# A change to a kernel

A Trainium2 kernel in Tile for eight cores. Each change is traced through the code before it is run; then its result is given, and at the end why.

## The inputs

From the reference program:

~~~python
kernel_name = 'mk_hybrid_d1_jaxref_r8_0cd0e3'
~~~

The reference program's inputs, by name, type and shape, before any split over the cores:

~~~text
L0_attn_a_x: bfloat16 [4, 512, 128]
L0_attn_a_proj_w: bfloat16 [2, 128, 512]
L0_attn_a_proj_b: bfloat16 [2, 512]
L0_attn_a_reto_w: bfloat16 [2, 128, 128]
L0_attn_a_reto_b: bfloat16 [2, 128]
L0_attn_a_ln1_g: bfloat16 [2, 128]
L0_attn_a_ln1_b: bfloat16 [2, 128]
L0_attn_a_ln2_g: bfloat16 [2, 128]
L0_attn_a_ln2_b: bfloat16 [2, 128]
L0_attn_a_ffn1_w: bfloat16 [2, 128, 512]
L0_attn_a_ffn1_b: bfloat16 [2, 512]
L0_attn_a_ffn2_w: bfloat16 [2, 512, 128]
L0_attn_a_ffn2_b: bfloat16 [2, 128]
L0_attn_a_lnf_g: bfloat16 [128]
L0_attn_a_lnf_b: bfloat16 [128]
L0_attn_b_Wq: bfloat16 [16, 128, 8]
L0_attn_b_Wk: bfloat16 [16, 128, 8]
L0_attn_b_Wv: bfloat16 [16, 128, 8]
L0_attn_b_Wo: bfloat16 [128, 128]
L0_attn_b_bo: bfloat16 [128]
L0_ffn_gate_w: bfloat16 [128, 8]
L0_ffn_w1: bfloat16 [8, 128, 512]
L0_ffn_w3: bfloat16 [8, 128, 512]
L0_ffn_w2: bfloat16 [8, 512, 128]
~~~

## The kernel

This version passes the check below.

~~~python
from contextlib import ExitStack
import numpy as np
import ml_dtypes
from concourse import mybir
import concourse.bass as bass
AF = mybir.ActivationFunctionType
ALU = mybir.AluOpType
AX = mybir.AxisListType
F32 = mybir.dt.float32
BF = mybir.dt.bfloat16
HF = mybir.dt.float16
NEG = -1e30
EPS = 1e-5
def input_shard_spec():
    return {"L0_attn_a_x": (("core_a", "core_b"), None, None)}
def _tables():
    gamma = np.float32(1.0) - np.float32(2.0) ** (-5.0 - np.arange(16, dtype=np.float32))
    g = np.repeat(gamma.astype(np.float64), 8)
    hd = np.arange(128)
    r = np.arange(128)
    var = ((hd[:, None] % 32) // 8 == np.arange(4)[None, :]).astype(np.float64)
    block = (hd[:, None] // 8 == hd[None, :] // 8).astype(np.float64)
    ident = np.eye(128)
    tri = (r[None, :] >= r[:, None]).astype(np.float64)
    onesexp = np.broadcast_to((np.arange(32)[None, :] // 8 == np.arange(4)[:, None]).astype(np.float64).reshape(1, 128), (128, 128))
    causal_n = np.where(r[None, :] <= r[:, None], 0.0, NEG)
    cb = np.concatenate([onesexp, ident, causal_n, causal_n.T], axis=1)
    tq = g[:, None] ** r[None, :]
    tk = (g[:, None] ** -r[None, :].astype(float))[:, None, :] * var[:, :, None]
    tkl = g[None, :] ** (128.0 - r[:, None])
    ch = np.concatenate([ident, tq, tk.reshape(128, 512), tkl, tri, block], axis=1)
    pf, ck = [], []
    for half in (0, 1):
        one = np.ones(128)
        co = np.stack([one * half, g**128, one if half == 0 else g**256, one * half], 1)
        ck.append((tkl[:, None, :] * co.T[None, :, :]).reshape(128, 512))
        aug = np.zeros((128, 5))
        aug[9::32, 0] = -60000.0
        aug[10::32, 1] = -60000.0
        aug[8::32, 2:5] = 1.0
        aug[9::32, 3] = 60000.0 * (half == 0)
        aug[10::32, 4] = 60000.0 * (half == 0)
        pf.append(np.concatenate([co, aug], axis=1))
    return cb.astype(ml_dtypes.bfloat16), ch.astype(np.float16), np.stack(pf).astype(np.float32), np.stack(ck).astype(np.float16)
def kernel(tc, ins, outs):
    nc = tc.nc
    V, S, T, G, SP = nc.vector, nc.scalar, nc.tensor, nc.gpsimd, nc.sync
    out = outs[0]
    I = {k.replace("L0_attn_a_", "a_").replace("L0_attn_b_", "b_").replace("L0_ffn_", "f_"): v for k, v in ins.items()}
    cb_np, ch_np, pf_np, ck_np = _tables()
    cb_d, ch_d, pf_d = nc.inline_tensor(cb_np, "cb"), nc.inline_tensor(ch_np, "ch"), nc.inline_tensor(pf_np, "pf")
    ck_d = nc.inline_tensor(ck_np, "ck")
    pid = nc.partition_id()
    half = pid % 2
    peer = (pid // 2) * 2 + (1 - half)
    groups = [list(range(8))]
    with (
        tc.sbuf_pool(name="const", bufs=1) as cp,
        tc.sbuf_pool(name="work", bufs=2) as wp,
    ):
        P = {}
        def pools(nbig, nsm, nacc, fp=True, np1=0):
            es = ExitStack()
            if nbig:
                P["big"] = es.enter_context(tc.psum_pool(name="pbig", bufs=nbig))
            if np1:
                P["p1"] = es.enter_context(tc.psum_pool(name="pp1", bufs=np1))
            P["sm"] = es.enter_context(tc.psum_pool(name="psm", bufs=nsm))
            if nacc:
                P["acc"] = es.enter_context(tc.psum_pool(name="pacc", bufs=nacc))
            P["fp"] = None
            if fp:
                pr = es.enter_context(tc.psum_pool(name="pres", bufs=1))
                P["res"] = pr.tile([128, 512], F32, name="res", tag="res")[:, 0:256]
            return es
        def big():
            return P["big"].tile([128, 1024], F32, name="big", tag="big")
        def small(dt=F32, pool="sm"):
            return P[pool].tile([128, 512], dt, name="sm", tag=pool)
        def smallb():
            return small(BF)
        def smallh():
            return small(HF)
        es = pools(2, 3, 0)
        def load(shape, dt, src, name, eng=SP):
            t = cp.tile(shape, dt, name=name)
            eng.dma_start(out=t[:], in_=src)
            return t
        brow = cp.tile([128, 2, 512], BF, name="brow")
        b1r = cp.tile([128, 2, 512], BF, name="b1r")
        V.memset(brow[:], 0.0)
        V.memset(b1r[:], 0.0)
        x0 = cp.tile([128, 4, 128], BF, name="x0")
        xd = I["a_x"][0].rearrange("(c p) d -> p c d", p=128)
        offs = [half, 1 - half, half + 2, 3 - half]
        SP.dma_start(out=x0[:, 0:2, :], in_=xd[:, 0:2, :])
        S.dma_start(out=x0[:, 2:4, :], in_=xd[:, 2:4, :])
        S.preload_act_table(AF.Gelu)
        ch0 = load([128, 256], HF, ch_d[:, 0:256], "ch0")
        ch = load([128, ch_np.shape[1] - 256], HF, ch_d[:, 256:], "cht")
        vec = cp.tile([12, 128], BF, name="vec")
        S.dma_start(out=vec[0:2, :], in_=I["a_ln1_g"][:, :])
        S.dma_start(out=vec[2:4, :], in_=I["a_ln1_b"][:, :])
        G.dma_start(out=vec[4:12, :], in_=I["a_proj_b"][:, :].rearrange("l (c d) -> (l c) d", c=4))
        pw = cp.tile([128, 2, 512], BF, name="pw")
        SP.dma_start(out=pw[:, 0, :], in_=I["a_proj_w"][0])
        SP.dma_start(out=brow[0:1], in_=I["a_proj_b"][:, :].unsqueeze(0))
        ck = load([128, 512], HF, ck_d[bass.ds(half, 1), :, :].rearrange("o p f -> p (o f)"), "ckt")
        pf = load([128, pf_np.shape[2]], F32, pf_d[bass.ds(half, 1), :, :].rearrange("o p f -> p (o f)"), "pft")
        rw = load([128, 2, 128], BF, I["a_reto_w"][:, :, :].rearrange("l d f -> d l f"), "rw")
        rows = cp.tile([128, 2, 128], BF, name="rows")
        rrow = load([1, 2, 128], BF, I["a_reto_b"][:, :].unsqueeze(0), "rrow")
        rr0 = load([128, 128], BF, I["a_reto_b"][0].unsqueeze(0).broadcast_to([128, 128]), "rr0")
        vec2 = cp.tile([4, 128], BF, name="vec2")
        SP.dma_start(out=vec2[0:2, :], in_=I["a_ln2_g"][:, :])
        SP.dma_start(out=vec2[2:4, :], in_=I["a_ln2_b"][:, :])
        SP.dma_start(out=b1r[0:1], in_=I["a_ffn1_b"][:, :].unsqueeze(0))
        f1 = cp.tile([128, 2, 512], BF, name="f1")
        SP.dma_start(out=f1[:, 0, :], in_=I["a_ffn1_w"][0])
        f2 = cp.tile([128, 2, 4, 128], BF, name="f2")
        SP.dma_start(out=f2[:, 0], in_=I["a_ffn2_w"][0].rearrange("(p c) d -> p c d", c=4))
        frow = load([1, 2, 128], BF, I["a_ffn2_b"][:, :].unsqueeze(0), "frow")
        SP.dma_start(out=pw[:, 1, :], in_=I["a_proj_w"][1])
        SP.dma_start(out=f1[:, 1, :], in_=I["a_ffn1_w"][1])
        SP.dma_start(out=f2[:, 1], in_=I["a_ffn2_w"][1].rearrange("(p c) d -> p c d", c=4))
        SP.dma_start(out=rows[:, 0, :], in_=I["a_lnf_g"][:].unsqueeze(0).broadcast_to([128, 128]))
        SP.dma_start(out=rows[:, 1, :], in_=I["a_lnf_b"][:].unsqueeze(0).broadcast_to([128, 128]))
        lnf = rows
        gwb = load([128, 8], BF, I["f_gate_w"][:, :], "gwb")
        cb = load(list(cb_np.shape), BF, cb_d[:, :], "cbt")
        w1 = load([128, 8, 512], BF, I["f_w1"][:, :, :].rearrange("e d f -> d e f"), "w1")
        w3 = load([128, 8, 512], BF, I["f_w3"][:, :, :].rearrange("e d f -> d e f"), "w3")
        w2 = load([128, 8, 4, 128], BF, I["f_w2"][:, :, :].rearrange("e (p c) d -> p e c d", c=4), "w2")
        wqkv = cp.tile([128, 3, 16, 8], BF, name="wqkv")
        for k, nm in enumerate(("b_Wq", "b_Wk", "b_Wv")):
            SP.dma_start(out=wqkv[:, k, :, :], in_=I[nm][:, :, :].rearrange("h d k -> d h k"))
        wo = load([128, 128], BF, I["b_Wo"][:, :], "wo")
        bo = load([128, 128], BF, I["b_bo"][:].unsqueeze(0).broadcast_to([128, 128]), "bo")
        onesexp = cb[:, 0:128].rearrange("p (i c) -> p i c", i=4)
        identb, mN, mT = cb[:, 128:256], cb[:, 256:384], cb[:, 384:512]
        ident, tq = ch0[:, 0:128], ch0[:, 128:256]
        tk = ch[:, 0:512].rearrange("p (i n) -> p i n", i=4)
        tkl, tri, block = ch[:, 512:640], ch[:, 640:768], ch[:, 768:896]
        co = lambda c: pf[:, c:c + 1]
        aug = lambda c: pf[:, 4 + c:5 + c]
        def fill(n):
            p = small()
            for _ in range(n):
                T.matmul(p[:, 0:256], lhsT=ident, rhs=ch0[:], start=True, stop=True)
        def table(func, dep):
            tt = wp.tile([128, 1], F32, name="tbl", tag="tbl")
            S.activation(tt[:], dep, func, scale=0.0)
        id32 = cp.tile([128, 128], F32, name="id32")
        ones = cp.tile([128, 256], HF, name="ones")
        G.memset(ones[:], 0.0)
        G.memset(ones[0:1, :], 1.0)
        mhalf = cp.tile([128, 4], F32, name="mhalf")
        G.memset(mhalf[:], -0.5)
        vT = cp.tile([128, 16], F32, name="vT")
        hb = cp.tile([128, 2], F32, name="hb")
        vxr = cp.tile([128, 2, 2, 544], HF, name="vxr")
        V.memset(vxr[:, 0], 0.0)
        sink = cp.tile([128, 4], F32, name="sink")
        sinka = cp.tile([128, 8], F32, name="sinka")
        for o in offs:
            V.memset(sink[:, bass.ds(o, 1)], 0.0)
        S.copy(sinka[:, bass.ds(peer, 1)], ones[:, 0:1])
        sinkp = cp.tile([128, 4], F32, name="sinkp")
        for o in offs[::2]:
            G.memset(sinkp[:, bass.ds(o, 1)], 0.0)
        vxa = cp.tile([128, 4, 544], HF, name="vxa")
        nmx = cp.tile([128, 2, 4, 128], HF, name="nmx")
        wx = cp.tile([128, 2, 4, 128], BF, name="wx")
        def diag(v):
            return v.rearrange("p (i x) -> p i x", x=136)[:, :, 0:128].rearrange("p i (j c) -> p i j c", c=32)[:, :, :, 0:8]
        def heads(v):
            return v.rearrange("p (j i d) -> p i j d", i=4, d=8)
        ET = mybir.EngineType
        def stats(x, n, tag, sel=None):
            st = wp.tile([128, n, 6], F32, name="st" + tag, tag="st")
            mv = wp.tile([128, n, 2], F32, name="mv" + tag, tag="mv")
            for t in range(n):
                V.bn_stats(st[:, t, :], x[:, t, :])
            for t in range(n):
                V.bn_aggr(mv[:, t, :], st[:, t, :] if sel is None else sel(st, t))
            return mv
        def rsqrt(mv, n, tag, mul=None, add=EPS):
            ve = wp.tile([128, n], F32, name="ve" + tag, tag="ve")
            if mul is None:
                V.tensor_scalar(ve[:], mv, add, None, ALU.add)
            else:
                V.tensor_scalar(ve[:], mv, mul, add, ALU.mult, ALU.add)
            rs = wp.tile([128, n], F32, name="rs" + tag, tag="rs")
            G.tensor_tensor(rs[:], ve[:], mhalf[:, 0:n], ALU.pow)
            return rs
        def center(x, mv, rs, n, tag, fine=False, sel=lambda x, t: x[:, t, :], then=None):
            xc = wp.tile([128, n, 128], HF, name="xc" + tag, tag="xc%d" % n)
            dg = wp.tile([128, n, 128], HF, name="dg" + tag, tag="dg%d" % n)
            for t in range(n):
                V.tensor_scalar(xc[:, t, :], sel(x, t), mv[:, t, 0:1], None, ALU.subtract)
            if fine:
                xl = wp.tile([128, n, 128], HF, name="xl" + tag, tag="xl%d" % n)
                for t in range(n):
                    V.scalar_tensor_tensor(xl[:, t, :], x[:, t, :], mv[:, t, 0:1], xc[:, t, :], ALU.subtract, ALU.subtract)
            if then:
                then()
            ps = [small(), small()]
            for t in range(n):
                d = ps[t % 2][:, t // 2 * 128:t // 2 * 128 + 128]
                V.tensor_scalar(dg[:, t, :], ident, rs[:, t:t + 1], None, ALU.mult)
                T.matmul(d, lhsT=xc[:, t, :], rhs=dg[:, t, :], start=True, stop=not fine)
                if fine:
                    T.matmul(d, lhsT=xl[:, t, :], rhs=dg[:, t, :], start=False, stop=True)
            return ps
        def ln_T(x, n, tag, fine=False):
            mv = stats(x, n, tag)
            return center(x, mv, rsqrt(mv[:, :, 1], n, tag), n, tag, fine)
        def bias_row(r):
            T.matmul(P["res"][:], lhsT=ones[0:1, 0:128], rhs=r.unsqueeze(1).broadcast_to([1, 2, 128]), start=False, stop=False, skip_group_check=True)
        def two(p):
            return p[:, 0:256].rearrange("p (t c) -> p t c", t=2)
        def affine(dst, ps, g_, b_):
            V.tensor_scalar(dst[0], ps[0], g_, b_, ALU.mult, ALU.add)
            S.activation(dst[1], ps[1], AF.Identity, bias=b_, scale=g_)
        xs = cp.tile([128, 2, 128], F32, name="xs")
        ubuf = cp.tile([128, 2, 128], HF, name="ubuf")
        uall = cp.tile([128, 8, 256], HF, name="uall")
        def retention(l, src):
            nt = 4 if l == 0 else 2
            own = [0, 2] if l == 0 else [0, 1]
            pbias = lambda c: vT[:, 4 + 4 * l + c:5 + 4 * l + c]
            xr = wp.tile([128, 2, 128], F32, name="xr", tag="xr")
            xT = wp.tile([128, nt, 128], HF, name="xT%d" % l)
            kvs = [0, 1, 3] if l == 0 else [0, 1]
            kvw = 256 if l == 0 else 512
            def kvbias():
                ks = [big()] + ([small()] if l == 0 else [])
                for u in range(len(kvs)):
                    T.matmul(kvp(ks, u)[:, 0:256], lhsT=ones[:, 0:128], rhs=brow[:, l, 128:384], start=(l == 1 or u % 2 == 0), stop=False, skip_group_check=True)
                if l == 0:
                    T.matmul(ks[1][:, 384:512], lhsT=ones[:, 0:128], rhs=brow[:, l, 256:384], start=False, stop=False, skip_group_check=True)
                return ks
            def kvp(ks, u):
                if l == 1:
                    return ks[0][:, u * 512:u * 512 + 256]
                return ks[u // 2][:, u % 2 * 256:u % 2 * 256 + 256]
            if l == 0:
                sel = lambda x, t: x[:, bass.ds(offs[t], 1), :].rearrange("p o f -> p (o f)")
                def vecs():
                    vt = small()
                    T.matmul(vt[:, 0:12], lhsT=vec[:], rhs=ident[0:12, 0:12], start=True, stop=True)
                    S.copy(vT[:, 0:12], vt[:, 0:12])
                    S.copy(id32[:], ident)
                    S.mul(hb[:], vT[:, 4:12].rearrange("p (l c) -> p l c", l=2)[:, :, 3], 0.5)
                mv = stats(x0, 4, "0", sel)
                rs00 = rsqrt(mv[:, :, 1], 4, "00", 1.0 + EPS, EPS * EPS)
                fill(8)
                ps = center(x0, mv, rs00, 4, "0", sel=sel, then=vecs)
                pk = kvbias()
                rs = rsqrt(mv[:, 0::2, 1], 2, "01")
                affine([xT[:, 0::2, :], xT[:, 1::2, :]], [two(p) for p in ps], vT[:, l:l + 1], vT[:, 2 + l:3 + l])
                for t in range(2):
                    G.tensor_copy(xs[:, t, :], sel(x0, 2 * t))
                for t in range(2):
                    G.tensor_scalar(xr[:, t, :], xs[:, t, :], mv[:, 2 * t, 0:1], rs[:, t:t + 1], ALU.subtract, ALU.mult)
                G.tensor_tensor(xr[:], xr[:], rr0[:].unsqueeze(1).broadcast_to([128, 2, 128]), ALU.add)
            else:
                pk = kvbias()
                fill(7)
                ps = ln_T(src, 2, "a1")
                fill(3)
                affine([xT[:, 0, :], xT[:, 1, :]], [p[:, 0:128] for p in ps], vT[:, l:l + 1], vT[:, 2 + l:3 + l])
            xo_ap = xT[:, 0::2, :] if l == 0 else xT[:]
            kn = wp.tile([128, 4, 128], HF, name="kn", tag="kn")
            vn = wp.tile([128, 3, 128], HF, name="vn", tag="vn")
            vx = vxr[:, l]
            qk = small()
            kx = wp.tile([128, 4, 2, 128], HF, name="kx")
            qT = wp.tile([128, 2, 128], HF, name="qT")
            scT = wp.tile([128, 2, 4, 4, 128], HF, name="scT")
            xob = wp.tile([128, 256], HF, name="xob")
            th = wp.tile([128, 256], HF, name="th")
            gt = wp.tile([128, 256], HF, name="gt")
            sR = wp.tile([128, 4, 128], HF, name="sR", tag="sR")
            res = P["res"]
            def kxe(t):
                V.scalar_tensor_tensor(kx[:, :, t, :], qk[:, 256 + t * 128:384 + t * 128].unsqueeze(1).broadcast_to([128, 4, 128]), pbias(1), tk, ALU.add, ALU.mult)
            def qeva():
                V.scalar_tensor_tensor(qT[:], two(qk), pbias(0), tq.unsqueeze(1).broadcast_to([128, 2, 128]), ALU.add, ALU.mult)
            def kv(u):
                return kvp(pk, u)[:, 0:128]
            def vv(u):
                return kvp(pk, u)[:, 128:256]
            def kvmm():
                for u, t in enumerate(kvs):
                    T.matmul(kvp(pk, u), lhsT=xT[:, t, :], rhs=pw[:, l, 128:384], start=False, stop=True, skip_group_check=True)
                if l == 0:
                    T.matmul(vv(3), lhsT=xT[:, 2, :], rhs=pw[:, l, 256:384], start=False, stop=True, skip_group_check=True)
            def score(t, jp):
                p = big()
                for i in range(4):
                    for j in (2 * jp, 2 * jp + 1):
                        T.matmul(p[:, j % 2 * 512 + i * 128: j % 2 * 512 + (i + 1) * 128], lhsT=kx[32 * j:32 * j + 32, i, t, :], rhs=qT[32 * j:32 * j + 32, t, :], start=True, stop=True)
                return scT[:, t, 2 * jp:2 * jp + 2].rearrange("p j i n -> p (j i) n"), p[:].rearrange("p (a n) -> p a n", n=128), jp
            def mask(a):
                d, sp, which = a
                if which == 0:
                    V.tensor_tensor(d, sp, tri.unsqueeze(1).broadcast_to([128, 8, 128]), ALU.mult)
                else:
                    for h in (slice(0, 4), slice(4, 8)):
                        S.copy(d[:, h], sp[:, h])
                        G.affine_select(out=d[:, h], in_=d[:, h], pattern=[[0, 4], [1, 128]], compare_op=ALU.is_ge, fill=0.0, base=0, channel_multiplier=-1)
            def gmm():
                pxo = small()
                T.matmul(pxo[:, 0:256], lhsT=pw[:, l, 384:512], rhs=xo_ap, start=True, stop=True)
                return pxo
            def gate(pxo):
                S.activation(xob[:], pxo[:, 0:256], AF.Identity, bias=pbias(3))
                S.activation(th[:], pxo[:, 0:256], AF.Tanh, bias=hb[:, l:l + 1], scale=0.5)
            def resid(t):
                T.matmul(res[:, t * 128:(t + 1) * 128], lhsT=id32[:], rhs=xr[:, t, :], start=(t == 0), stop=False, skip_group_check=True)
            def av(t, jp):
                for i in range(4):
                    for j in jp:
                        T.matmul(ret[32 * j:32 * j + 32, t * 128:(t + 1) * 128], lhsT=vx[:, t, 128 * i + 32 * j:128 * i + 32 * j + 32], rhs=scT[:, t, j, i, :], start=(t == 0 and i == 0), stop=False, skip_group_check=True, tile_position=(0, 32 * j))
            def inter(R, t):
                T.matmul(ret[:, t * 128:(t + 1) * 128], lhsT=R, rhs=qT[:, t, :], start=False, stop=False, skip_group_check=True)
            def gated():
                V.scalar_tensor_tensor(gt[:], th[:], 1.0, xob[:], ALU.add, ALU.mult)
            if l == 0:
                T.matmul(qk[:, 256:512], lhsT=pw[:, l, 128:256], rhs=xo_ap, start=True, stop=True)
                T.matmul(qk[:, 0:256], lhsT=pw[:, l, 0:128], rhs=xo_ap, start=True, stop=True)
                kvmm()
                kxe(0)
                for u in range(2):
                    S.copy(vn[:, u, :], vv(u))
                S.copy(diag(vx[:, 0]), heads(vv(0)))
                qeva()
                V.tensor_tensor(kn[:, 3, :], kv(2), ck[:, 384:512], ALU.mult)
                S.copy(vn[:, 2, :], vv(2))
                S.copy(diag(vx[:, 1]), heads(vv(3)))
                m = score(0, 1)
                pxo = gmm()
                mask(m)
                for c, u in enumerate((1, 0, 1)):
                    V.tensor_tensor(kn[:, c, :], kv(u), ck[:, c * 128:(c + 1) * 128], ALU.mult)
                m = score(0, 0)
                kxe(1)
                gate(pxo)
                pu = small()
                T.matmul(pu[:, 0:128], lhsT=kn[:, 0, :], rhs=vn[:, 1, :], start=True, stop=True)
                for c, u in ((1, 0), (2, 1), (3, 2)):
                    T.matmul(pu[:, 128:256], lhsT=kn[:, c, :], rhs=vn[:, u, :], start=(c == 1), stop=(c == 3))
                mask(m)
                m1 = score(1, 1)
                mask(m1)
                resid(0)
                m2 = score(1, 0)
                resid(1)
                V.tensor_tensor(sR[:, 0:2], two(pu), block.unsqueeze(1).broadcast_to([128, 2, 128]), ALU.mult)
                mask(m2)
                gated()
                vt = small()
                T.matmul(vt[:, 0:4], lhsT=vec2[:], rhs=ident[0:4, 0:4], start=True, stop=True)
                S.copy(vT[:, 12:16], vt[:, 0:4])
                ret = small()
                av(0, range(4))
                for t in range(2):
                    inter(sR[:, t], t)
                av(1, (2, 3))
                av(1, (0, 1))
            else:
                T.matmul(qk[:, 256:512], lhsT=pw[:, l, 128:256], rhs=xo_ap, start=True, stop=True)
                T.matmul(qk[:, 0:256], lhsT=pw[:, l, 0:128], rhs=xo_ap, start=True, stop=True)
                kvmm()
                kxe(0)
                qeva()
                for u in (0, 1):
                    S.copy(vn[:, u, :], vv(u))
                for u in range(2):
                    S.copy(diag(vx[:, u]), heads(vv(u)))
                for u in range(2):
                    V.tensor_tensor(kn[:, u, :], kv(u), tkl, ALU.mult)
                pxo = gmm()
                fill(2)
                m = score(0, 1)
                pu = small()
                for u in range(2):
                    T.matmul(pu[:, u * 128:(u + 1) * 128], lhsT=kn[:, u, :], rhs=vn[:, u, :], start=True, stop=True)
                kxe(1)
                V.tensor_tensor(ubuf[:], two(pu), block.unsqueeze(1).broadcast_to([128, 2, 128]), ALU.mult)
                with tc.collective(replica_groups=groups, shared_outs=[uall[:]], sems=1, stream="u") as cc:
                    (recv,) = cc.sems
                    n = cc.remote_dma_broadcast_einops(uall[:], ubuf[:].rearrange("p t c -> p (t c)"), remote_sem=recv, repeat="R p f -> S p R f")
                    cc.wait_inc(recv, n, acquire=[uall[:]])
                gate(pxo)
                mask(m)
                m = score(0, 0)
                mask(m)
                fill(3)
                m1 = score(1, 1)
                mask(m1)
                m2 = score(1, 0)
                gated()
                mask(m2)
                S.activation(sR[:, 1], ubuf[:, 0], AF.Copy, scale=co(1))
                for c, u in ((0, 0), (2, 0), (3, 1)):
                    S.activation(sR[:, c], uall[:, bass.ds(peer, 1), u * 128:(u + 1) * 128].rearrange("p o f -> p (o f)"), AF.Copy, scale=co(c))
                bias_row(rrow[:, l, :])
                ret = small()
                av(0, range(4))
                inter(sR[:, 1], 1)
                fill(2)
                av(1, (2, 3))
                av(1, (0, 1))
                for c in (0, 2, 3):
                    inter(sR[:, c], min(c, 1))
            gd = wp.tile([128, 256], HF, name="gd")
            for t in range(2):
                c = slice(t * 128, (t + 1) * 128)
                V.scalar_tensor_tensor(gd[:, c], ret[:, c], 0.5, gt[:, c], ALU.mult, ALU.mult)
                T.matmul(res[:, c], lhsT=gd[:, c], rhs=rw[:, l, :], start=False, stop=True, skip_group_check=True)
            return two(res)
        def ffn(l, src):
            res = P["res"]
            ph = [big(), big()]
            b1v = b1r[:, l, :].rearrange("p (q c) -> p c q", c=4)
            for c in range(4):
                T.matmul(ph[c // 2][:, c % 2 * 256:c % 2 * 256 + 256], lhsT=b1v[:, c, :], rhs=ones[:], start=(c % 2 == 0), stop=False, skip_group_check=True)
            fill(5)
            ps = ln_T(src, 2, "f%d" % l)
            fill(3)
            if l == 1:
                for k in range(2):
                    for i in range(4):
                        G.tensor_copy(wx[:, k, i].rearrange("p (j c) -> p j c", j=4)[:, :, 0:8], wqkv[:, k].rearrange("p (j i) d -> p i j d", i=4)[:, i])
            xT2 = wp.tile([128, 256], HF, name="xT2")
            affine([xT2[:, 0:128], xT2[:, 128:256]], [p[:, 0:128] for p in ps], vT[:, 12 + l:13 + l], vT[:, 14 + l:15 + l])
            hh = wp.tile([128, 4, 256], HF, name="hh")
            f1v = f1[:, l, :].rearrange("p (q c) -> p c q", c=4)
            for h in range(2):
                for c in (2 * h, 2 * h + 1):
                    T.matmul(ph[h][:, c % 2 * 256:c % 2 * 256 + 256], lhsT=f1v[:, c, :], rhs=xT2[:], start=False, stop=True, skip_group_check=True)
                S.activation(hh[:, 2 * h:2 * h + 2, :], ph[h][:, 0:512].rearrange("p (c n) -> p c n", c=2), AF.Gelu)
            bias_row(frow[:, l, :])
            for c in range(4):
                for t in range(2):
                    T.matmul(res[:, t * 128:(t + 1) * 128], lhsT=hh[:, c, t * 128:(t + 1) * 128], rhs=f2[:, l, c, :], start=False, stop=(c == 3), skip_group_check=True)
            if l == 0:
                V.memset(vxr[:, 1], 0.0)
                V.memset(wx[:], 0.0)
                V.memset(nmx[:], 0.0)
            else:
                V.memset(vxa[:], 0.0)
            return two(res)
        x0b = cp.tile([128, 2, 128], F32, name="x0b")
        x1 = cp.tile([128, 2, 128], F32, name="x1")
        with tc.manual_schedule(engines={ET.PE, ET.DVE, ET.Activation, ET.Pool}):
            xp = None
            for l in range(2):
                xp = retention(l, xp)
                xp = ffn(l, xp)
            G.tensor_tensor(x0b[:], xs[:], lnf[:, 1:2, :].broadcast_to([128, 2, 128]), ALU.add)
            table(AF.Silu, vT[:, 0:1])
            fill(10)
            mv = stats(xp, 2, "lf")
            rs = rsqrt(mv[:, :, 1], 2, "lf")
            xhf = wp.tile([128, 2, 128], F32, name="xhf")
            for t in range(2):
                V.scalar_tensor_tensor(xhf[:, t, :], xp[:, t, :], mv[:, t, 0:1], lnf[:, 0, :], ALU.subtract, ALU.mult)
            for t in range(2):
                V.scalar_tensor_tensor(x1[:, t, :], xhf[:, t, :], rs[:, t:t + 1], x0b[:, t, :], ALU.mult, ALU.add)
        es.close()
        def moe(x, xin, odt, nm, pre=None):
            fill(7 if pre else 14)
            mv, rs = pre if pre else (None, None)
            if pre is None:
                mv = stats(xin, 2, nm)
                rs = rsqrt(mv[:, :, 1], 2, nm)
            ps = center(xin, mv, rs, 2, nm, True)
            xT = wp.tile([128, 256], HF, name="xTm")
            V.tensor_copy(xT[:, 0:128], ps[0][:, 0:128])
            S.copy(xT[:, 128:256], ps[1][:, 0:128])
            bank = [None]
            def up(e, w):
                p = big()
                wv = w[:, e, :].rearrange("p (q c) -> p c q", c=4)
                for c in range(4):
                    T.matmul(p[:, c * 256:(c + 1) * 256], lhsT=wv[:, c, :], rhs=xT[:], start=True, stop=True)
                return p
            sil = wp.tile([128, 8, 1024], HF, name="sil", bufs=1)
            hs = wp.tile([128, 8, 4, 256], HF, name="hs", bufs=1)
            xa = wp.tile([128, 2, 128], F32, name="xa", tag="xa")
            xo = cp.tile([128, 2, 128], odt, name="xo" + nm)
            def silu(e):
                a = up(e, w1)
                S.activation(sil[:, e, :], a[:], AF.Silu)
            def prod(e):
                b = up(e, w3)
                h = hs[:, e].rearrange("p c n -> p (c n)")
                for c in ((slice(0, 512), slice(512, 1024)) if e == 7 else (slice(0, 1024),)):
                    V.tensor_tensor(h[:, c], b[:, c], sil[:, e, c], ALU.mult)
            def down(e):
                y = small() if e < 7 else big()
                w = 128 if e < 7 else 512
                for cs in ((0, 1), (2, 3)):
                    for t in range(2):
                        for c in cs:
                            T.matmul(y[:, t * w:t * w + 128], lhsT=hs[:, e, c, t * 128:(t + 1) * 128], rhs=w2[:, e, c, :], start=(c == 0 and (t == 0 or e == 7)), stop=(c == 3), skip_group_check=True)
                if e < 6:
                    yg = wp.tile([128, 2, 128], F32, name="yg", tag="yg", bufs=3)
                    for t in range(2):
                        S.activation(yg[:, t, :], y[:, t * 128:(t + 1) * 128], AF.Copy, scale=gate[:, t, e:e + 1])
                    for t in ((slice(0, 1), slice(1, 2)) if e == 5 else (slice(0, 2),)):
                        G.tensor_tensor(xa[:, t], (x if e == 0 else xa)[:, t], yg[:, t], ALU.add)
                else:
                    for t in range(2):
                        V.scalar_tensor_tensor((xo if e == 7 else xa)[:, t, :], y[:, t * w:t * w + 128], gate[:, t, e:e + 1], xa[:, t, :], ALU.mult, ALU.add)
            silu(0)
            silu(1)
            xTl = wp.tile([128, 256], HF, name="xTl")
            for t in range(2):
                V.tensor_tensor(xTl[:, t * 128:(t + 1) * 128], ps[t][:, 0:128], xT[:, t * 128:(t + 1) * 128], ALU.subtract)
            pl = small()
            for t in range(2):
                T.matmul(pl[:, t * 8:(t + 1) * 8], lhsT=xT[:, t * 128:(t + 1) * 128], rhs=gwb[:], start=True, stop=False)
                T.matmul(pl[:, t * 8:(t + 1) * 8], lhsT=xTl[:, t * 128:(t + 1) * 128], rhs=gwb[:], start=False, stop=True)
            lg = wp.tile([128, 2, 8], F32, name="lg")
            V.tensor_copy(lg[:], pl[:, 0:16].rearrange("p (t e) -> p t e", t=2))
            mx = wp.tile([128, 2, 8], F32, name="mx")
            for t in range(2):
                V.max(out=mx[:, t, :], in_=lg[:, t, :])
            sm = wp.tile([128, 2], F32, name="smid")
            G.tensor_tensor(sm[:], mx[:, :, 0], mx[:, :, 1], ALU.add)
            df = wp.tile([128, 2, 8], F32, name="df")
            ge = wp.tile([128, 2, 8], F32, name="ge")
            for t in range(2):
                G.tensor_scalar(df[:, t, :], lg[:, t, :], 2.0, sm[:, t:t + 1], ALU.mult, ALU.subtract)
            for t in range(2):
                G.tensor_scalar(ge[:, t, :], lg[:, t, :], mx[:, t, 1:2], 0.5, ALU.is_ge, ALU.mult)
            prod(0)
            silu(2)
            tg = wp.tile([128, 2, 8], F32, name="tg")
            S.activation(tg[:], df[:], AF.Tanh, scale=0.5)
            gate = wp.tile([128, 2, 8], F32, name="gate")
            G.tensor_tensor(tg[:], tg[:], ge[:], ALU.mult)
            G.tensor_tensor(gate[:], tg[:], ge[:], ALU.add)
            for e in range(1, 6):
                prod(e)
                silu(e + 2)
                if e < 5:
                    down(e - 1)
            if nm == "m0":
                table(AF.Exp, sil[:, 7, 0:1])
            prod(6)
            down(4)
            prod(7)
            for e in (5, 6, 7):
                down(e)
            return xo
        es = pools(3, 2, 0, False)
        with tc.manual_schedule(engines={ET.PE, ET.DVE, ET.Activation, ET.Pool}):
            x2 = moe(x1, x1, F32, "m0")
        qx = cp.tile([128, 4, 2, 128], HF, name="qx")
        qx2 = cp.tile([128, 4, 2, 128], HF, name="qx2")
        kx = cp.tile([128, 4, 4, 128], HF, name="kxb")
        x2b = cp.tile([128, 2, 128], F32, name="x2b")
        woT = cp.tile([128, 128], BF, name="woT")
        xTo = cp.tile([128, 2, 128], HF, name="xTo")
        xalls = []
        with tc.manual_schedule(engines={ET.PE, ET.DVE, ET.Activation, ET.Pool}):
            fill(18)
            ps = ln_T(x2, 2, "at")
            V.tensor_copy(xTo[:, 0, :], ps[0][:, 0:128])
            S.copy(xTo[:, 1, :], ps[1][:, 0:128])
            for t in range(2):
                xa_ = cp.tile([128, 8, 128], HF, name="xall%d" % t)
                with tc.collective(replica_groups=groups, shared_outs=[xa_[:]], sems=1, stream="x%d" % t) as cc:
                    (recv,) = cc.sems
                    n = cc.remote_dma_broadcast_einops(xa_[:], xTo[:, t, :], remote_sem=recv, repeat="R p f -> S p R f")
                    cc.wait_inc(recv, n, acquire=[xa_[:]])
                xalls.append(xa_)
            G.tensor_tensor(x2b[:], x2[:], bo[:].unsqueeze(1).broadcast_to([128, 2, 128]), ALU.add)
        es.close()
        es = pools(0, 4, 1, False, 3)
        xpeer = lambda t: xalls[t][:, bass.ds(peer, 1), :].rearrange("p o f -> p (o f)")
        nd = small(pool="acc")
        def warm(n):
            for _ in range(n):
                T.matmul(nd[:, 0:256], lhsT=ident, rhs=ch0[:], start=True, stop=True, skip_group_check=True)
        def proj(w, ip):
            p = small()
            for ii in range(2):
                T.matmul(p[:, ii * 256:(ii + 1) * 256], lhsT=wx[:, w, 2 * ip + ii], rhs=xTo[:], start=True, stop=True)
            return p[:].rearrange("p (i t n) -> p i t n", i=2, t=2)
        def kpeer(t):
            p = small()
            for i in range(4):
                T.matmul(p[:, i * 128:(i + 1) * 128], lhsT=wx[:, 1, i], rhs=xpeer(t), start=True, stop=True)
            return p[:].rearrange("p (i n) -> p i n", i=4)
        def vproj(src, t, o):
            pv = small()
            T.matmul(pv[:, 0:128], lhsT=src, rhs=wqkv[:, 2].rearrange("p h k -> p (h k)"), start=True, stop=True)
            return lambda f: f(diag(vxa[:, 2 * t + o]), heads(pv[:, 0:128]))
        first = [True] * 4
        grp = [(0, (0, 1)), (0, (2, 3))] + [(1, (i,)) for i in range(4)]
        rc = wp.tile([128, 256], F32, name="rc")
        ao = wp.tile([128, 256], HF, name="ao")
        pTs = {}
        def p1mm(g, jp):
            t, il = grp[g]
            nb = 2 + 2 * t
            W = nb * 128
            ps = [small(pool="p1") for _ in range(2)]
            ops = []
            for ii, i in enumerate(il):
                for jj in range(2):
                    j = 2 * jp + jj
                    ops.append(lambda ii=ii, jj=jj, j=j, i=i: T.matmul(ps[jj][:, ii * W:(ii + 1) * W], lhsT=qx[32 * j:32 * j + 32, i, t, :], rhs=kx[32 * j:32 * j + 32, i, 0:nb, :], start=(ii == 0), stop=False, skip_group_check=True))
            def fin():
                for jj in range(2):
                    for ii in range(len(il)):
                        o = (ii + 1) * W
                        T.matmul(ps[jj][:, o - 256:o - 128], lhsT=identb, rhs=mN, start=False, stop=True, skip_group_check=True)
                    V.tensor_reduce(nmx[:, t, il[0]:il[-1] + 1, 32 * (2 * jp + jj) + 8], ps[jj][:].rearrange("p (i n) -> p i n", n=W), AX.X, ALU.max, negate=True)
            return ops, fin
        def q2(g):
            t, il = grp[g]
            pq = small()
            for ii, i in enumerate(il):
                T.matmul(pq[:, ii * 128:(ii + 1) * 128], lhsT=wx[:, 0, i], rhs=xTo[:, t, :], start=True, stop=False)
                T.matmul(pq[:, ii * 128:(ii + 1) * 128], lhsT=nmx[:, t, i, :], rhs=ident, start=False, stop=True)
            d, p = qx2[:, il[0]:il[-1] + 1, t, :], pq[:, 0:128 * len(il)].rearrange("p (i n) -> p i n", n=128)
            if g == 5:
                V.tensor_scalar(d, p, aug(t), None, ALU.add)
            else:
                S.activation(d, p, AF.Identity, bias=aug(t))
        def p2mm(g, jp):
            t, il = grp[g]
            nb = 2 + 2 * t
            W = nb * 128
            if g not in pTs:
                pTs[g] = wp.tile([128, 4, len(il), W], HF, name="pT%d" % t, tag="pT", bufs=3)
            pT = pTs[g]
            pss = [small() for _ in range(2)]
            ops = [lambda: T.matmul(pss[0][:, 0:256], lhsT=identb, rhs=cb[:, 128:384], start=True, stop=True, skip_group_check=True)] * (1 if g == 4 else 2 if 0 < 2 * g + jp < 3 else 0)
            for ii, i in enumerate(il):
                for b in range(nb):
                    for jj in range(2):
                        j = 2 * jp + jj
                        o = ii * W + b * 128
                        ops.append(lambda o=o, j=j, i=i, b=b, ii=ii, jj=jj: T.matmul(pss[jj][:, o:o + 128], lhsT=kx[32 * j:32 * j + 32, i, b, :], rhs=qx2[32 * j:32 * j + 32, i, t, :], start=(ii == 0 and b == 0), stop=False, skip_group_check=True))
            def fin():
                for jj in range(2):
                    for ii in range(len(il)):
                        o = (ii + 1) * W
                        T.matmul(pss[jj][:, o - 256:o - 128], lhsT=identb, rhs=mT, start=False, stop=True, skip_group_check=True)
                    S.activation(pT[:, 2 * jp + jj], pss[jj][:].rearrange("p (i n) -> p i n", n=W), AF.Exp, scale=float(1.0 / np.sqrt(8.0)))
            return ops, fin
        def both(a, b):
            (o1, f1_), (o2, f2_) = a, b
            n = max(len(o1), len(o2)) // 2
            for k in range(n):
                for o in (o2, o1):
                    for f in o[2 * k:2 * k + 2]:
                        f()
            f2_()
            f1_()
        def one(a):
            for f in a[0]:
                f()
            a[1]()
        def av(g, part, kinds=(0, 1)):
            t, il = grp[g]
            pT = pTs[g]
            nb = 2 + 2 * t
            order = [b for b in range(nb) if b != nb - 2] + [nb - 2]
            for b in order[part * nb // 2:(part + 1) * nb // 2]:
                for ii, i in enumerate(il):
                    for j in range(4 if 0 in kinds else 0):
                        T.matmul(nd[32 * j:32 * j + 32, t * 128:(t + 1) * 128], lhsT=vxa[:, b, 128 * i + 32 * j:128 * i + 32 * j + 32], rhs=pT[:, j, ii, b * 128:(b + 1) * 128], start=first[j], stop=False, skip_group_check=True, tile_position=(0, 32 * j))
                        first[j] = False
                    for j in range(4 if 1 in kinds else 0):
                        T.matmul(nd[32 * j:32 * j + 32, 256 + t * 128:256 + (t + 1) * 128], lhsT=onesexp[:, i, :], rhs=pT[:, j, ii, b * 128:(b + 1) * 128], start=False, stop=False, skip_group_check=True, tile_position=(0, 32 * j))
        def norm(t):
            c = slice(t * 128, (t + 1) * 128)
            V.reciprocal(rc[:, c], nd[:, 256 + t * 128:384 + t * 128])
            V.tensor_tensor(ao[:, c], nd[:, c], rc[:, c], ALU.mult)
        with tc.manual_schedule(engines={ET.PE, ET.DVE, ET.Activation}):
            pq, pk = [], []
            for ip in range(2):
                pq.append(proj(0, ip))
                pk.append(proj(1, ip))
            def kown(ip):
                S.activation(kx[:, 2 * ip:2 * ip + 2, 0::2, :], pk[ip], AF.Identity, bias=aug(2))
            kown(0)
            for ip in range(2):
                for t in range(2):
                    V.tensor_scalar(qx[:, 2 * ip:2 * ip + 2, t, :], pq[ip][:, :, t, :], aug(t), None, ALU.add)
            warm(2)
            p = kpeer(0)
            S.activation(kx[:, 0:2, 1, :], p[:, 0:2], AF.Identity, bias=aug(3))
            kown(1)
            V.tensor_scalar(kx[:, 2:4, 1, :], p[:, 2:4], aug(3), None, ALU.add)
            warm(4)
            one(p1mm(0, 0))
            p = kpeer(1)
            warm(2)
            S.activation(kx[:, :, 3, :], p, AF.Identity, bias=aug(4))
            one(p1mm(0, 1))
            pwo = small()
            T.matmul(pwo[:, 0:128], lhsT=wo[:], rhs=ident, start=True, stop=True)
            for t in range(2):
                vproj(xTo[:, t, :], t, 0)(S.copy)
            S.copy(woT[:], pwo[:, 0:128])
            one(p1mm(1, 1))
            q2(0)
            for t in range(2):
                vproj(xpeer(t), t, 1)(S.copy)
            one(p1mm(1, 0))
            for g in range(4):
                if g == 0:
                    one(p2mm(g, 0))
                    one(p1mm(g + 2, 1))
                else:
                    both(p2mm(g, 0), p1mm(g + 2, 1))
                q2(g + 1)
                if g > 0:
                    av(g - 1, 0)
                both(p2mm(g, 1), p1mm(g + 2, 0))
                if g > 0:
                    av(g - 1, 1)
            one(p2mm(4, 0))
            q2(5)
            norm(0)
            one(p2mm(4, 1))
            one(p2mm(5, 0))
            av(3, 0)
            av(3, 1)
            one(p2mm(5, 1))
            av(4, 0)
            av(4, 1)
            table(AF.Silu, pTs[5][:, 3, 0, 0:1])
            po = small()
            spare = small(pool="p1")
            def wo_(c):
                for s_ in range(2):
                    T.matmul(po[64 * c:64 * c + 64, s_ * 128:(s_ + 1) * 128], lhsT=ao[:, c * 128 + s_:c * 128 + 128:2], rhs=woT[:], start=False, stop=True, skip_group_check=True, tile_position=(0, 64 * c))
            for s_ in range(2):
                for c in range(2):
                    T.matmul(po[64 * c:64 * c + 64, s_ * 128:(s_ + 1) * 128], lhsT=id32[:, s_::2], rhs=x2b[:, c, :], start=(s_ == 0), stop=False, skip_group_check=True, tile_position=(0, 64 * c))
            for k in (1, 0):
                av(5, 0, (k,))
                av(5, 1, (k,))
            wo_(0)
            norm(1)
            for _ in range(6):
                T.matmul(spare[:, 0:256], lhsT=ident, rhs=ch0[:], start=True, stop=True)
            wo_(1)
            x3 = cp.tile([128, 2, 128], F32, name="x3")
            for _ in range(8):
                T.matmul(spare[:, 0:256], lhsT=ident, rhs=ch0[:], start=True, stop=True)
            mv3 = stats(two(po), 2, "m1")
            for t in range(2):
                S.copy(x3[:, t, :], po[:, t * 128:(t + 1) * 128])
            rs3 = rsqrt(mv3[:, :, 1], 2, "m1")
        es.close()
        es = pools(3, 2, 0, False)
        with tc.manual_schedule(engines={ET.PE, ET.DVE, ET.Activation, ET.Pool}):
            x4 = moe(x3, x3, BF, "m1", (mv3, rs3))
        od = out[:, :, :].rearrange("b (c q s) d -> q b c (s d)", q=64, s=2)
        oall = cp.tile([128, 8, 256], BF, name="oall")
        for a in range(2):
            pa_ = slice(64 * a, 64 * a + 64)
            with tc.collective(replica_groups=groups, shared_outs=[oall[pa_]], sems=1, stream="o%d" % a) as cc:
                (recv,) = cc.sems
                n = cc.remote_dma_broadcast_einops(oall[pa_], x4[pa_].rearrange("p s d -> p (s d)"), remote_sem=recv, repeat="R p f -> S p R f")
                cc.wait_inc(recv, n, acquire=[oall[pa_]])
            ov = oall[pa_].rearrange("p (b h) f -> p b h f", h=2)
            for h in range(2):
                ((SP, G), (S, G))[a][h].dma_start(out=od[:, :, 2 * a + h, :], in_=ov[:, :, h, :])
        es.close()
~~~

## The check

Each version is built for the chip and then run in the instruction-level simulator with its race detector on. The run must end, and the outputs must be finite and agree with the reference within bounds. A version can fail by a data race, a semaphore race, a deadlock, NaN or inf, wrong values, a read of memory that it has not written, or a refusal by the build. The simulator fills memory that was never written with NaN and refuses most reads of bytes that still belong to an earlier tile. Tile gives a tile its slot at its first write; tiles of one tag take their slots in the order in which the code first writes them, while other ready work may be reordered; a deadlock over slots is found when the kernel is built.

## Change 1, to the kernel above

~~~diff
--- before.py
+++ after.py
@@ -643,7 +643,7 @@
                 pTs[g] = wp.tile([128, 4, len(il), W], HF, name="pT%d" % t, tag="pT", bufs=3)
             pT = pTs[g]
             pss = [small() for _ in range(2)]
-            ops = [lambda: T.matmul(pss[0][:, 0:256], lhsT=identb, rhs=cb[:, 128:384], start=True, stop=True, skip_group_check=True)] * (1 if g == 4 else 2 if 0 < 2 * g + jp < 3 else 0)
+            ops = [lambda: T.matmul(pss[0][:, 0:256], lhsT=identb, rhs=cb[:, 128:384], start=True, stop=True, skip_group_check=True)] * ((1, 3, 3, 2)[2 * g + jp] if g < 2 else 1 if g == 4 else 0)
             for ii, i in enumerate(il):
                 for b in range(nb):
                     for jj in range(2):
@@ -705,7 +705,7 @@
             warm(4)
             one(p1mm(0, 0))
             p = kpeer(1)
-            warm(2)
+            warm(4)
             S.activation(kx[:, :, 3, :], p, AF.Identity, bias=aug(4))
             one(p1mm(0, 1))
             pwo = small()
@@ -713,6 +713,7 @@
             for t in range(2):
                 vproj(xTo[:, t, :], t, 0)(S.copy)
             S.copy(woT[:], pwo[:, 0:128])
+            warm(3)
             one(p1mm(1, 1))
             q2(0)
             for t in range(2):
~~~

### Trace

1. The diff, in order.
 - Hunk 1, in `p2mm`: alters how many filler matmuls lead `ops`. Each writes `pss[0][:, 0:256]` (tag `sm`, one PSUM bank per tile). The old count was 2 for (g, jp) = (0,1) and (1,0), 1 for g = 4, else 0. The new count is 1, 3, 3, 2 for (0,0), (0,1), (1,0), (1,1), and 1 for g = 4.
 - Hunk 2: `warm(2)` after `kpeer(1)` becomes `warm(4)`, writing `nd[:, 0:256]` (tag `acc`).
 - Hunk 3: a new `warm(3)` before `one(p1mm(1, 1))`, also on `nd`.

2. Hunks 2 and 3: can a filler spoil the accumulator `nd`? The first real writer is `av`, whose first call is `av(g - 1, 0)` under `if g > 0`, at g = 1. Both `warm` calls come earlier in program order on the same engine. `av` then uses `start=first[j]` with `first = [True] * 4`, once per 32-partition quadrant j. The Trainium skill (PSUM page) says such a first matmul clears the bits over the whole bank on the quadrants it writes, so filler sums in columns 0 to 255 are overwritten, and columns 256 to 511 have clear bits for the denominator's `start=False`. No other engine reads `nd` until `norm(0)`. Operands `ident` and `ch0[:]` are those of the earlier `warm` calls, loaded long before. These two hunks are harmless.

3. Hunk 1, are the fillers themselves legal and harmless? `identb` is [128,128] and `cb[:, 128:384]` is [128,256], giving [128,256] in one bank. They write `pss[0]` with `start=True`, before the real op (ii = 0, b = 0, jj = 0), also `start=True`, clears the bits again. Each later block in `pss[0]` then finds clear bits and overwrites, so filler values do not survive, provided every real op runs. That depends on who issues the list.

4. Who issues it? For g = 0: `one(p2mm(g, 0))`, then `both(p2mm(g, 1), p1mm(g + 2, 0))`. For g = 1: both halves go through `both`. `one` iterates over all of `a[0]`, so 1 + 8 = 9 ops at (0,0) are all issued; likewise at g = 4, through `one(p2mm(4, 0))` and `one(p2mm(4, 1))`. 

5. `both` computes `n = max(len(o1), len(o2)) // 2` and issues `o[2 * k:2 * k + 2]` for k in range(n). Does an odd length lose an op? Take (0,1): `grp[0]` is `(0, (0, 1))`, so t = 0, nb = 2, W = 256. Real ops number 2 (ii) × 2 (b) × 2 (jj) = 8; with 3 fillers len(o1) = 11. `p1mm(2, 0)` has one i and two jj, so len(o2) = 2. Then n = 11 // 2 = 5. Trip k = 0 issues indices 0 and 1; k = 2 issues 4 and 5; k = 4 issues 8 and 9. Index 10 is never issued. The former count 2 made 10 ops, n = 5, all issued.

6. Which op is index 10? The nesting is ii, b, jj, so it is ii = 1, b = 1, jj = 1: `o` = 1·256 + 128 = 384, the write of `pss[1][:, 384:512]`. Does anything else write those columns? Fillers touch only `pss[0]`. `fin` adds `mT` at `o - 256:o - 128`, with o = 256 and 512: columns 0:128 and 256:384. So 384:512 of this `pss[1]` tile have no writer.

7. Who reads them? `S.activation(pT[:, 2 * jp + jj], pss[jj][:].rearrange(...), AF.Exp, ...)` reads all 512 columns, including 384:512 of `pss[1]`. The `sm` pool has four slots, so those bytes are whatever an earlier tile in that bank left. A start flag clears bits, not data, per the Trainium skill (PSUM page), so nothing renews them. The check refuses such a read.

8. The remaining case (1,0): again 8 + 3 = 11 ops against `p1mm(3, 1)`'s 2, n = 5, and `pss[1][:, 384:512]` is lost likewise. (1,1): 8 + 2 = 10, all issued. For g = 2 and 3 the count is 0 fillers plus 1·4·2 = 8 ops, even.

9. Forecast: the fault is certain on every schedule, since the op is omitted while the program is traced. It is first met at the Exp of (0,1), as a read of columns this tile never received. Were the read allowed, stale values would enter `pT` and give wrong outputs, but the refusal comes first. No slot order or semaphore changes, so no deadlock or race outranks it.

Verdict before the run: it reads memory that it has not written, or goes out of bounds (chance of passing: 3 in 100).

### Result

The version read memory that it had not written, or went out of bounds.

~~~text
concourse.bass_interp.WorkerFailure: Worker process crashed during simulation: 1 (exit code 1), 2 (exit code 1), 3 (exit code 1), 4 (exit code 1), 5 (exit code 1), 6 (exit code 1), 7 (exit code 1), 8 (exit code 1)
Worker 1 raised RuntimeError: Attempt to read data for psum tensor sm_1244 (id: 104) accessed memory that's potentially conflicting with
- sm_1212 (line 79, id: 98)
(The other workers' errors are in this exception's `raised`, and on stderr.)
~~~

## Trying a fix

Steps 5 to 7 found this fault: the refused read of psum tensor sm_1244, whose bytes still conflict with sm_1212, fits the unissued last op. The repair can make `both` issue an odd final op; rounding `n` up serves (0,1) and (1,0) and keeps every new filler count.

~~~diff
--- before.py
+++ after.py
@@ -660,5 +660,5 @@
         def both(a, b):
             (o1, f1_), (o2, f2_) = a, b
-            n = max(len(o1), len(o2)) // 2
+            n = (max(len(o1), len(o2)) + 1) // 2
             for k in range(n):
                 for o in (o2, o1):
~~~

With 11 ops `n` becomes 6, and trip k = 5 issues index 10, so all 512 columns of `pss[1]` are written before the Exp. Lists of even length keep their `n`, and a slice past the end of the shorter list is empty. The extra fillers stay on TensorE ahead of their tile's real ops or of `av`, so no new slot or reader appears. A second, hidden fault is unlikely. Chance of passing: 95 in 100.

The patched version passed the check.

The run confirms that issuing the last op of an 11-entry list ends the refused read, and that no second fault shows in the check; the patched version was not run on a chip. The patch cures the fault and gives up none of the change: all filler counts and both `warm` hunks stay, though no run tested those hunks alone. Even filler counts in `p2mm` would be another place to mend.

## Why change 1 failed

The rule that decides is the slice arithmetic in `both`: a floored half of an odd length makes one trip too few, and the entry left over is never traced. Before the change both affected calls had 2 + 8 = 10 ops, and that even length protected the floor division.

A chip would be harmed too: by the code, one 128-column block of scores is never computed in each of the two calls, and their Exps would take leftover PSUM contents into `pT` (not run).

The trace in hindsight. The forecast was right, and steps 5 to 7 decided it. The recount agrees, as do the even lengths for (1,1), 10, and for g = 2 and 3, 8. Step 3 left its condition, "provided every real op runs", open, and step 5 answered it. The result settles that the checker refuses the read before any wrong value is compared. The patched version changes only `both` and passes, so the fillers and the extra `warm` calls, taken together, are harmless to the check. The second place, (1,0) in step 8, is cured by the same line.

To carry over. When a change alters the length of a list that another function issues in pairs with a floored trip count, recount every length for parity and find which entry falls off the end and who reads what it should have written.
